# A change to a kernel

A Trainium2 kernel in raw Bass. Each change is traced through the code before it is run; then its result is given, and at the end why.

## The inputs

From the reference program:

~~~python
kernel_name = 'mk_adaln_ffn_d1_seqx_r8_534d3f'
~~~

The reference program's inputs, by name, type and shape:

~~~text
x: float32 [128, 32, 512]
cond_512: float32 [128, 64]
L0_cond_weights: float32 [4, 32, 32, 3]
L0_cond_biases: float32 [4, 32]
L0_cond_mod_w: float32 [4, 32, 64]
L0_cond_mod_b: float32 [4, 32]
L0_ffn_gate_w: float32 [16, 512]
L0_ffn_bias: float32 [16]
L0_ffn_Wg: float32 [16, 256, 512]
L0_ffn_Wu: float32 [16, 256, 512]
L0_ffn_Wd: float32 [16, 512, 256]
L0_ffn_Sg: float32 [256, 512]
L0_ffn_Su: float32 [256, 512]
L0_ffn_Sd: float32 [512, 256]
~~~

## The kernel

This version passes the check below. Parts that the changes do not touch are left out, as marked.

~~~python
from contextlib import ExitStack
import concourse.bass as bass
from concourse import mybir
P = 128
F32 = mybir.dt.float32
F32R = mybir.dt.float32r
BF16 = mybir.dt.bfloat16
I32 = mybir.dt.int32
U32 = mybir.dt.uint32
ALU = mybir.AluOpType
ACT = mybir.ActivationFunctionType
AX_X = mybir.AxisListType.X
def mk_adaln_ffn(nc, x, xq, styleT, taps, placed_taps, small, modT, gateT, Wup, Wdn, Sup, Sdn, out):
    B, C, L = x.shape
    NL, K = modT.shape[1], taps.shape[3]
    SD = styleT.shape[0]
    E, _, HC, I2 = Wup.shape
    I, H = I2 // 2, HC * P
    TOPK = 4
    T = B * C
    G = T // P
    NB = P // C
    IC = I // P
    JOB = 2 * P
    MAXJOBS = T // JOB
    assert 2 * MAXJOBS == T // P
    COLS = T // P
    PAD = 2 * P
    FIRST, SAME, UP, DOWN, NM = 0, 2, 4, 5, 8
    Q = P // C
    W = 2 * L // Q
    V = L // Q
    VP = xq.shape[3]
    STACKS = 4
    SCALE = 1.0 / float(C * K * K) ** 0.5
    assert L == 512 and H == L and C * NB == P and 2 * I == 512 and NL == 4 and K == 3
    JOBS = TOPK * T // JOB + E
    BK = (1 / 8, 3 / 8, 3 / 8, 1 / 8)
    UPK = tuple(2 * b for b in BK)
    PLACED_UP, PLACED_DOWN, PLACED = 4, 8, 20
    R = 4
    ROUNDS = G // R - 1
    LAST = R * ROUNDS
    assert G % R == 0 and R % 2 == 0
    LATE = 6
    FULL = ROUNDS - 1
    F = FULL * R
    ENDS = [(R, F + 1, F + 2, F + 3, 2, 0), (2, F + 4, F + 4, F + 5, 3, 0), (2, F + 5, F + 5, F + 6, 3, 2)]
    ENDS += [(1, F + 6, F + 6, F + 7, 0, 0), (1, F + 7, F + 7, F + 8, 1, 0), (2, F + 9, F + 9, F + 10, 0, 0)]
    NUMBERS = FULL - 1 + len(ENDS)
    assert sum(r[0] for r in ENDS) + (FULL - 1) * R == G
    x_rows = x.rearrange("b c l -> (b c) l")
    h_rows = nc.dram_tensor("h_rows", [T + PAD, H], F32, kind="Internal").ap()
    lists = nc.dram_tensor("lists", [P * E * COLS, 2], F32, kind="Internal").ap()
    with ExitStack() as ctx:
        def sb(name, shape, dt=F32):
            buffer = ctx.enter_context(nc.sbuf_tensor(name, shape, dt))
            size = 2 if dt == BF16 else 4
            for n in shape[1:]:
                size *= n
            if 0 < size % 64 <= 32:
                ctx.enter_context(nc.sbuf_tensor(f"{name}_gap", [P, 8], F32))
            return buffer
        def sem(name):
            return ctx.enter_context(nc.semaphore(name))
        bank = [ctx.enter_context(nc.psum_tensor(f"bank{i}", [P, 512], F32)) for i in range(8)]
        ident = sb("ident", [P, P])
        tri = sb("tri", [P, P], BF16)
        ones = sb("ones", [P, P], BF16)
# ... lines 70 to 98 left out
        gwt = sb("gwt", [P, HC, 2, E], F32R)
# ... lines 100 to 103 left out
        wup = [[sb(f"wup{b}_{x}", [P, HC, 2 * I], F32R) for x in ("hi", "lo")] for b in range(2)]
        wdn = [[sb(f"wdn{b}_{x}", [P, IC, H], F32R) for x in ("hi", "lo")] for b in range(2)]
# ... lines 106 to 114 left out
        t3 = sb("t3", [P, NB, W])
        t3f = sb("t3f", [P, NB])
        hrow = sb("hrow", [P, 2, NB, L // Q])
        orow = sb("orow", [P, 2, L])
        xt = [sb("xt_hi", [P, 2, HC, P], F32R), sb("xt_lo", [P, 2, HC, P], F32R)]
        sg = sb("sg", [P, 2, I])
        z = sb("z", [P, 2, I])
        zt = [sb("zt_hi", [P, 2, IC, P], F32R), sb("zt_lo", [P, 2, IC, P], F32R)]
        logit = sb("logit", [P, R, E])
        sig = sb("sig", [P, R, E])
        sc = sb("sc", [P, R, E])
        top = sb("top", [P, R, 8])
        topi = sb("topi", [P, R, 8], U32)
        topf = sb("topf", [P, R, TOPK])
        tsum = sb("tsum", [P, R])
        tsum2 = sb("tsum2", [P, R])
        trec = sb("trec", [P, R])
        hot = sb("hot", [P, R, TOPK, E])
        mask = sb("mask", [P, R + 1, E], BF16)
# ... lines 134 to 145 left out
        before = sb("before", [P, E + 1, E])
# ... lines 147 to 153 left out
        first = sb("first", [P, E + 1])
# ... lines 155 to 159 left out
        gid = sb("gid", [P, 2], I32)
        sid = sb("sid", [P, 2], I32)
        sid_next = sb("sid_next", [P, 2], I32)
        names = ("style_loaded taps_loaded placed_loaded0 placed_loaded1 placed_loaded2 bias_loaded gate_loaded iota_done consts_done dve_step mixed_ready pos_ready "
                 "s_psum wts_hi wts_lo dem_psum sqrt_done s_ready s2_ready scales_ready "
                 "raw_loaded w_hi w_lo fill_written "
                 "x_loaded0 x_loaded1  base_loaded0 base_loaded1 x0_hi x0_lo "
                 "l0_done l1_done l2_done l3_done t1_ready t2_ready t3_ready h_ready "
                 "x1_ready x1_stacked x2_ready x3_ready xt_t xt_hi xt_lo up_done sg_ready z_ready "
                 "logits_done sig_ready mask_ready prefix_done place_ready zt_t zt_hi zt_lo down_done "
                 "o_ready h_written0 h_written1 o_written0 o_written1 o_last scattered scattered0 scattered1 "
                 "lists_loaded count_done table_ready logit_ready "
                 "gather_id b_gathered0 b_gathered1 b_xt_t b_xt_hi b_xt_lo b_gate b_up b_sg b_z b_zt_hi b_zt_lo "
                 "b_down b_y scatter_id b_added0 b_added1 landed_pool landed_act landed_dve landed_pe landed_sp").split()
        S = {n: sem(n) for n in names}
        LANDS = {nc.gpsimd.engine: "pool", nc.scalar.engine: "act", nc.vector.engine: "dve", nc.tensor.engine: "pe"}
        def land(eng):
            eng.sem_inc(S[f"landed_{LANDS[eng.engine]}"], 1)
        def hi_passes(pe, dst, terms):
            for n, (lhs, rhs, data_moves) in enumerate(terms):
                for a in range(2):
                    r = pe.matmul(dst, lhs[a if data_moves else 0], rhs[0 if data_moves else a],
                                  start=n == 0 and a == 0, stop=False)
            return r
        def lo_passes(pe, dst, terms, last=True):
            for n, (lhs, rhs, data_moves) in enumerate(terms):
                r = pe.matmul(dst, lhs[0 if data_moves else 1], rhs[1 if data_moves else 0],
                              start=False, stop=last and n == len(terms) - 1)
            return r
        def in_lists(value, least, most):
            return nc.s_assert_within(value, least, most, skip_runtime_bounds_check_because=
                                      "an expert has at most MAXJOBS jobs, so its columns are its own in the lists")
# ... lines 192 to 199 left out
                    def one():
                        at = first_job(i, first, 1 - u)
                        end = eng.value_load(table[0:1, bass.ds(i, 1), 3], min_val=1, max_val=JOBS)
                        with eng.If(first + 1 < end):
                            other_jobs(first, end, at, 1 - u)
                        land(eng)
                        return end
# ... lines 207 to 211 left out
        MATRICES = ((placed, 0, FIRST, 2), (placed, 2, SAME, 2), (mixed, 0, UP, 1), (mixed, 1, DOWN, 3))
        def within(g, least, most):
            return not isinstance(g, int) or least <= g < most
        def half(g, it, u, back):
            return (g - back) // 2 if isinstance(g, int) else it * (R // 2) + (R + 1 + u - back) // 2
        def end_of(g, phase):
            for n, r in enumerate(ENDS):
                if isinstance(g, int) and r[phase] == g:
                    return FULL + n, r
            return None
        def settled(g, it, u):
            if isinstance(g, int):
                end = end_of(g, 3)
                return (end[1][0], end[0]) if end else (0, 0)
            return (R, it + 1) if u == 2 else (0, 0)
        def is_late(g):
            return isinstance(g, int) and G - LATE <= g - 2 < G
        def turned_out(g):
            n = g - (G + 2 - LATE) if isinstance(g, int) else -1
            if n < 0 or n == LATE - 1:
                return [a[:, 0] for a in xt]
            if n == 0:
                return [a[:, 1] for a in xt]
            if n == 1:
                return [xlate[:, a] for a in range(2)]
            if n == 2:
                parts = [a[:].rearrange("p b v -> p (b v)") for a in x0]
            elif n == 3:
                parts = [x1p[:, a].rearrange("p b v -> p (b v)") for a in range(2)]
            else:
                parts = [x1[:, a].rearrange("p b r v -> p (b r v)") for a in range(2)]
            return [a[:, 0:HC * P].rearrange("p (c t) -> p c t", c=HC) for a in parts]
        def bodies(eng, body, end):
            for g in range(R + 1):
                body(g, None, None)
            with eng.Fori(0, FULL - 1) as it:
                for u in range(R):
                    body(it * R + (R + 1 + u), it, u)
            for g in range(F + 1, end):
                body(g, None, None)
        LATE_UP, LATE_Z, LATE_DOWN = (6, 1), (0, 2), (5, 3)
# ... lines 253 to 269 left out
            def stack(g):
                sp.wait_ge(S["x1_ready"], g * 2 + 2)
                if not (isinstance(g, int) and g == 0):
                    sp.wait_ge(S["l1_done"], g * 2)
                for plane, to, part, rows, back in ((0, 1, 0, 3, 0), (0, 0, 3, 1, 1), (1, 0, 1, 3, 0), (1, 3, 0, 1, -1)):
                    dst = slice(max(back, 0), V + min(back, 0))
                    src = slice(max(-back, 0), V + min(-back, 0))
                    sp.dma_start(x1[C * to:C * (to + rows), :, :, plane, dst].rearrange("p a b u -> p (a b) u").bitcast(F32),
                                 x1p[C * part:C * (part + rows), :, :, src].rearrange("p a b u -> p (a b) u").bitcast(F32)).then_inc(S["x1_stacked"], 16)
# ... lines 279 to 303 left out
            def load_expert(number):
                sp.dma_start(wraw[:], Wup[bass.ds(number, 1)].rearrange("a p c i -> p (a c) i")).then_inc(S["raw_loaded"], 16)
                sp.dma_start(wdraw[:], Wdn[bass.ds(number, 1)].rearrange("a p c h -> p (a c) h")).then_inc(S["raw_loaded"], 16)
# ... lines 307 to 340 left out
            def scatter(home, r, done):
                land(pool)
                for k in range(TOPK):
                    pool.indirect_dma_start(
                        out=lists, out_offset=bass.IndirectOffsetOnAxis(ap=place[:, home, r, k:k + 1], axis=0),
                        in_=entry[:, home, r, k, :], in_offset=None).then_inc(S[done], 16)
            def full_round(number, it):
                settling = it * R + (R + 3)
                pool.wait_ge(S["place_ready"], number)
                for r in range(R):
                    if number is FULL:
                        if r:
                            pool.wait_ge(S["x3_ready" if r % 2 == 0 else "x2_ready"], (settling + r // 2 + r % 2) * 4 + 4)
                    elif r < R - 1:
                        pool.wait_ge(S["x2_ready"], (settling + 1 + r) * 4 + 4)
                    else:
                        pool.wait_ge(S["x3_ready"], (settling + r) * 4 + 4)
                    scatter(2, r, "scattered")
# ... lines 359 to 374 left out
            def column(i):
                return pool.value_load(table[0:1, bass.ds(i, 1), 1], min_val=0, max_val=(E - 1) * COLS)
            def gather(u):
                pool.indirect_dma_start(out=xg[:, u, :], out_offset=None, in_=h_rows,
                                        in_offset=bass.IndirectOffsetOnAxis(ap=gid[:, u:u + 1], axis=0)).then_inc(S[f"b_gathered{u}"], 16)
# ... lines 380 to 387 left out
            def add(u):
                pool.indirect_dma_start(out=out, out_offset=bass.IndirectOffsetOnAxis(ap=sid[:, u:u + 1], axis=0),
                                        in_=yb[:, u, :], in_offset=None, compute_op=ALU.add).then_inc(S[f"b_added{u}"], 16)
# ... lines 391 to 404 left out
            def job(j, here, ahead):
                for u in range(2):
                    pool.wait_ge(S[f"b_gathered{u}"], 16 * (j + 1))
                land(pool)
                pool.tensor_copy(gid[:], all_lists[:, bass.ds(ahead, 2), 0]).then_inc(S["gather_id"], 1)
                for u in range(2):
                    pool.wait_ge(S["gather_id"], j + 2)
                    pool.wait_ge(S["b_xt_t"], j * 2 + (1 + u))
                    land(pool)
                    gather(u)
                add_last(j)
                pool.tensor_copy(sid_next[:], all_lists[:, bass.ds(here, 2), 0]).then_inc(S["scatter_id"], 1)
# ... lines 417 to 434 left out
        def _(act):
            def weights_hi(n, b, c):
                dst = wup[b][0][:, c, :] if c < HC else wdn[b][0][:, c - HC, :]
                raw = wraw[:, c, :] if c < HC else wdraw[:, c - HC, :]
                if c == 0:
                    act.wait_ge(S["raw_loaded"], n * 32 + 32)
                act.activation(dst, raw, ACT.Copy).then_inc(S["w_hi"], 1)
            act.dma_start(smalls[:], small).then_inc(S["bias_loaded"], 16)
            act.dma_start(wtap[:].rearrange("i l o k -> i (l o k)"), taps.rearrange("i l o k -> i (l o k)")).then_inc(S["taps_loaded"], 16)
            act.dma_start(placed[:, 0:PLACED_UP], placed_taps[:, 0:PLACED_UP]).then_inc(S["placed_loaded0"], 16)
            def matrix_hi(n):
                src, at, to, m = MATRICES[n]
                act.activation(cwt[0][:, to:to + m], src[:, at:at + m], ACT.Copy).then_inc(S["wts_hi"], 1)
            act.wait_ge(S["placed_loaded0"], 16)
            for n in range(2):
                matrix_hi(n)
            def first_in(g, par, k):
                act.wait_ge(S[f"x_loaded{par}"], 16 * (k + 1))
                land(act)
                for b in range(NB):
                    r = act.activation(x0[0][:, b], xraw[:, par, b], ACT.Copy, scale=s[:, 0, bass.ds(g * NB + b, 1)])
                r.then_inc(S["x0_hi"], 1)
            def evac(g, samples, src, dst, l, done):
                for n, b in enumerate(samples):
                    r = act.activation(dst[:, n], src[:, n], ACT.Identity, scale=cA[:, l, bass.ds(g * NB + b, 1)],
                                       bias=cB[:, l, bass.ds(g * NB + b, 1)])
                r.then_inc(done, 1)
            def layer0(g):
                act.wait_ge(S["l0_done"], g + 1)
                if not (isinstance(g, int) and g == 0):
                    act.wait_ge(S["x1_ready"], g * 2)
                land(act)
                evac(g, range(NB), bank[0][:].rearrange("p (b v) -> p b v", b=NB), t1, 0, S["t1_ready"])
            def late_gate(n):
                act.wait_ge(S["up_done"], n + 1)
                act.wait_ge(S["z_ready"], max(n - 1, G - LATE))
                act.activation(sg[:, n % 2, :], bank[LATE_UP[n % 2]][:, 0:I], ACT.Sigmoid).then_inc(S["sg_ready"], 1)
            def body(g, it, u):
# ... lines 473 to 475 left out
                def scores():
                    end = end_of(g, 1)
                    many, seat = (end[1][0], end[1][5]) if end else (R, 0) if u == 0 else (0, 0)
                    if many:
                        act.wait_ge(S["logit_ready"], g - 1)
                        act.activation(sig[:, 0:many], logit[:, seat:seat + many], ACT.Sigmoid).then_inc(S["sig_ready"], 1)
                if within(g, 0, G - 1):
                    layer0(g + 1)
                for ph in range(2):
                    if ph == 1 and stage:
                        act.wait_ge(S["xt_t"], g - 1)
                        act.activation(turned_out(g)[0].rearrange("p q (b c) -> p q b c", b=NB),
                                       bank[4][:].rearrange("p (b q c) -> p q b c", b=NB, q=Q), ACT.Copy).then_inc(S["xt_hi"], 1)
                    if conv:
                        act.wait_ge(S["l1_done"], g * 2 + (ph + 1))
# ... lines 491 to 514 left out
                for ph in range(2):
                    if ph == 1 and shared:
                        act.wait_ge(S["zt_t"], g - 1)
                        act.activation(zt[0][:, 0].rearrange("p c t -> p (c t)"), bank[7][:, 0:I], ACT.Copy).then_inc(S["zt_hi"], 1)
                    if conv:
                        act.wait_ge(S["l2_done"], g * 2 + (ph + 1))
                        if not (first and g == 0):
                            act.wait_ge(S["x3_ready"], g * 4 - 2 + 2 * ph)
                        land(act)
                        evac(g, (2 * ph, 2 * ph + 1), bank[1 + ph][:].rearrange("p (b w) -> p b w", b=2),
                             t3[:, 2 * ph:2 * ph + 2, :], 2, S["t3_ready"])
                if conv:
                    scores()
                if first and g in (R - 1, R):
                    for c in range(HC + IC):
                        if c // 3 == g - (R - 1):
                            weights_hi(1, 1, c)
            act.wait_ge(S["s_ready"], 1)
            first_in(0, 0, 0)
            act.wait_ge(S["dem_psum"], 1)
            act.activation(dv[:].rearrange("p l g -> p (l g)"), bank[4][:, 0:NL * B], ACT.Sqrt,
# ... lines 536 to 542 left out
            act.wait_ge(S["gate_loaded"], 16)
            act.activation(gwt[:, :, 0, :], gnat[:], ACT.Copy).then_inc(S["wts_hi"], 1)
            for c in range(HC + IC):
                weights_hi(0, 0, c)
            act.wait_ge(S["scales_ready"], 2)
            bodies(act, body, G + 2)
            def late_z_in(n):
                act.wait_ge(S["zt_t"], n + 1)
                act.activation(zt[0][:, n % 2].rearrange("p c t -> p (c t)"), bank[LATE_Z[n % 2]][:, 0:I], ACT.Copy).then_inc(S["zt_hi"], 1)
            for n in range(G - LATE + 2, G):
                late_gate(n)
                late_z_in(n - 2)
            for n in range(G - 2, G):
                late_z_in(n)
            def turned_in(j, u):
                act.wait_ge(S["b_xt_t"], j * 2 + (u + 1))
                act.activation(xt[0][:, u].rearrange("p c t -> p (c t)"), bank[4 + u][:], ACT.Copy).then_inc(S["b_xt_hi"], 1)
            for u in range(2):
                turned_in(0, u)
            def job(j, ahead, b):
                def w(*chunks):
                    for c in chunks if ahead is not None else ():
                        weights_hi(ahead, 1 - b, c)
                def gate(c):
                    act.wait_ge(S["b_gate"], j * 2 + (c + 1))
                    act.activation(sg[:, c, :], bank[2 * c][:, 0:JOB], ACT.Sigmoid).then_inc(S["b_sg"], 1)
                def z_in(c):
                    act.wait_ge(S["b_z"], j * 2 + (c + 1))
                    act.activation(zt[0][:, :, c, :], z[:, c, :].rearrange("p (u t) -> p u t", u=2), ACT.Copy).then_inc(S["b_zt_hi"], 1)
                gate(0)
                w(0)
# ... lines 574 to 581 left out
            def first_job(i, first, b):
                job(first, i + 2, b)
            def other_jobs(first, end, at, b):
                with act.Fori(first + 1, end) as j:
                    job(j, None, b)
            routed(act, first_job, other_jobs)
        @block.vector
        def _(dve):
            count = [0]
            def link(ins):
                ins.then_inc(S["dve_step"], 1)
                count[0] += 1
                dve.wait_ge(S["dve_step"], count[0])
            dve.memset(zrow[:], 0.0)
            dve.memset(epsb[:], 1e-8)
            for a in range(2):
                dve.memset(x1[:, a, :, 0, 0].bitcast(F32), 0.0)
                dve.memset(x1[:, a, :, 1, V - 1].bitcast(F32), 0.0)
                dve.memset(x2[a][:, :, :, V:V + 2].bitcast(F32), 0.0)
                dve.memset(x3[a][:, 1, :, 0:1].bitcast(F32), 0.0)
            dve.memset(edge[:].rearrange("p b w -> p (b w)"), 0.0)
            link(dve.memset(mask[:, R, :], 0.0))
            dve.wait_ge(S["iota_done"], 9)
            link(dve.memset(all_lists[:].rearrange("p n w -> p (n w)"), 0.0))
            dve.tensor_copy(all_lists[:, :, 0].rearrange("p (n a) -> p n a", a=2),
                            pad_i[:].rearrange("p (n a) -> p n a", n=1).broadcast_to([P, E * COLS // 2, 2]))
            dve.memset(tsum[:], 0.0).then_inc(S["consts_done"], 1)
            dve.wait_ge(S["taps_loaded"], 16)
            link(dve.tensor_tensor(wsq[:].rearrange("i l o k -> i (l o k)"), wtap[:].rearrange("i l o k -> i (l o k)"),
                                   wtap[:].rearrange("i l o k -> i (l o k)"), ALU.mult))
            link(dve.reduce_sum(wsum[:].rearrange("i l o -> i (l o)"), wsq[:].rearrange("i l o k -> i (l o) k"), AX_X))
            dve.tensor_copy(wsqt[:], wsum[:].rearrange("i l (q o) -> i l q o", q=1).broadcast_to([C, NL, Q, C]))
# ... lines 614 to 619 left out
            def matrix_lo(n):
                src, at, to, m = MATRICES[n]
                dve.wait_ge(S["wts_hi"], n + 1)
                minus(cwt[1][:, to:to + m], src[:, at:at + m], cwt[0][:, to:to + m]).then_inc(S["wts_lo"], 1)
            def minus(lo, src, hi):
                return dve.tensor_tensor(lo, src, hi.bitcast(F32), ALU.subtract)
            def first_in(g, par):
                dve.wait_ge(S["x0_hi"], g + 1)
                for b in range(NB):
                    r = dve.scalar_tensor_tensor(out=x0[1][:, b], in0=xraw[:, par, b], scalar=s[:, 0, bass.ds(g * NB + b, 1)],
                                                 in1=x0[0][:, b].bitcast(F32), op0=ALU.mult, op1=ALU.subtract)
                r.then_inc(S["x0_lo"], 1)
# ... lines 632 to 634 left out
            def layer0(g):
                dve.wait_ge(S["t1_ready"], g + 1)
                if not (isinstance(g, int) and g == 0):
                    dve.wait_ge(S["x1_stacked"], g * (16 * STACKS))
                dve.tensor_copy(x1p[:, 0], t1[:]).then_inc(S["x1_ready"], 1)
                dve.wait_ge(S["x1_ready"], g * 2 + 1)
                minus(x1p[:, 1], t1[:], x1p[:, 0]).then_inc(S["x1_ready"], 1)
            dve.wait_ge(S["sqrt_done"], 1)
            def inverse(l):
                return dve.reciprocal(d[:, l:l + 2].rearrange("p l g -> p (l g)"), dv[:, l:l + 2].rearrange("p l g -> p (l g)"))
# ... lines 645 to 648 left out
            def mixture(to, m, at, weights, sem_name):
                dve.wait_ge(S[sem_name], 16)
                for n, weight in enumerate(weights):
                    term = placed[:, at + n * m:at + n * m + m].rearrange("p t m -> p (t m)")
                    mix = mixed[:, to:to + m].rearrange("p t m -> p (t m)")
                    if n == 0:
                        r = dve.tensor_scalar(mix, term, weight, None, ALU.mult)
                    else:
                        r = dve.scalar_tensor_tensor(out=mix, in0=term, scalar=weight, in1=mix, op0=ALU.mult, op1=ALU.add)
                    if n < len(weights) - 1:
                        link(r)
                r.then_inc(S["mixed_ready"], 1)
# ... lines 661 to 684 left out
            dve.wait_ge(S["wts_hi"], len(MATRICES) + 1)
            dve.tensor_tensor(gwt[:, :, 1, :], gnat[:], gwt[:, :, 0, :].bitcast(F32), ALU.subtract).then_inc(S["wts_lo"], 1)
            def weights_lo(n, b, c):
                dst = wup[b][1][:, c, :] if c < HC else wdn[b][1][:, c - HC, :]
                hi = wup[b][0][:, c, :] if c < HC else wdn[b][0][:, c - HC, :]
                raw = wraw[:, c, :] if c < HC else wdraw[:, c - HC, :]
                dve.wait_ge(S["w_hi"], n * (HC + IC) + (c + 1))
                dve.tensor_tensor(dst, raw, hi.bitcast(F32), ALU.subtract).then_inc(S["w_lo"], 1)
            base = [count[0], 0, None]
            def step(ins):
                base[1] += 1
                ins.then_inc(S["dve_step"], 1)
                dve.wait_ge(S["dve_step"], base[0] + base[1] if base[2] is None else base[2] + base[1])
            across = lambda a, n: a.rearrange("p r (a e) -> p r a e", a=1).broadcast_to([P, a.shape[1], n, a.shape[2]])
            every = lambda a, n: a.rearrange("p (a e) -> p a e", a=1).broadcast_to([P, n, a.shape[1]])
            def choose(number, many):
                dve.wait_ge(S["sig_ready"], number)
                step(dve.tensor_tensor(sc[:, 0:many], sig[:, 0:many], every(biasrow, many), ALU.add))
                land(dve)
                for r in range(many):
                    ins = dve.max(top[:, r], sc[:, r])
                step(ins)
                dve.reduce_sum(tsum[:, 0:many], top[:, 0:many, 0:TOPK], AX_X)
                for r in range(many):
                    ins = dve.max_index(topi[:, r], top[:, r], sc[:, r])
                step(ins)
            def mark(many):
                step(dve.tensor_copy(topf[:, 0:many], topi[:, 0:many, 0:TOPK]))
                dve.tensor_scalar(tsum2[:, 0:many], tsum[:, 0:many], 1e-20, None, ALU.add)
                step(dve.tensor_tensor(hot[:, 0:many].rearrange("p r k e -> p (r k) e"), every(iota_e[:], many * TOPK),
                                       topf[:, 0:many].rearrange("p r (k a) -> p (r k) a", a=1).broadcast_to([P, many * TOPK, E]), ALU.is_equal))
                dve.reciprocal(trec[:, 0:many], tsum2[:, 0:many])
                with nc.allow_low_precision(reason="zeros and ones"):
                    dve.reduce_sum(mask[:, 0:many], hot[:, 0:many].rearrange("p r k e -> p r e k"), AX_X).then_inc(S["mask_ready"], 1)
            def settle(number, many):
                dve.wait_ge(S["prefix_done"], number)
                with nc.allow_low_precision(reason="counts up to the number of groups"):
                    if many > 1:
                        step(dve.reduce_sum(msum[:], mask[:, 0:many].rearrange("p r e -> p e r"), AX_X))
                        dve.tensor_tensor(mask[:, R, :], mask[:, R, :], msum[:], ALU.add)
                    else:
                        dve.tensor_tensor(mask[:, R, :], mask[:, R, :], mask[:, 0, :], ALU.add)
                dve.tensor_tensor(pos[:, 0:many], bank[7][:, 0:many * E].rearrange("p (r e) -> p r e", r=many),
                                  every(region[:], many), ALU.add).then_inc(S["pos_ready"], 1)
            def places(number, home, seat, many, scatters):
                if scatters is not None:
                    dve.wait_ge(S[scatters[0]], scatters[1])
# ... lines 732 to 741 left out
                land(dve)
                dve.tensor_tensor(place[:, home, seat:seat + many], lane_i[:, 0:many], col_i[:, 0:many], ALU.add).then_inc(S["place_ready"], 1)
            def late_z(n):
                dve.wait_ge(S["sg_ready"], n + 1)
                dve.wait_ge(S["zt_t"], max(n - 1, G - LATE))
                step(dve.tensor_tensor(z[:, n % 2, :], sg[:, n % 2, :], bank[LATE_UP[n % 2]][:, 0:I], ALU.mult))
                dve.tensor_tensor(z[:, n % 2, :], z[:, n % 2, :], bank[LATE_UP[n % 2]][:, I:2 * I], ALU.mult).then_inc(S["z_ready"], 1)
            def last_round(number):
                many, _, _, _, home, seat = ENDS[number - FULL]
                if many == R:
                    scatters = ("scattered", (FULL - 1) * (16 * TOPK * R) + 16)
                else:
                    scatters = ("scattered0", 16 * TOPK) if number == NUMBERS else None
                places(number, home, seat, many, scatters)
            def body(g, it, u):
                conv, stage, early = within(g, 0, G), within(g, 2, G + 2), isinstance(g, int)
                shared = stage and not is_late(g)
                odd = g % 2 if early else (R + 1 + u) % 2
                many, number = settled(g, it, u)
                def gathered():
                    if stage:
                        dve.wait_ge(S["logits_done"], g - 1)
                        seat = (u - 1) % R if not early else (g - 2) % R if g - 2 < LAST else (g - 2 - LAST) // 3
                        dve.reduce_sum(logit[:, seat], bank[0][:, 0:2 * E].rearrange("p (a e) -> p e a", a=2),
                                       AX_X).then_inc(S["logit_ready"], 1)
                def routing():
                    if many and early:
                        last_round(number)
                    elif many:
                        places(number, 2, 0, many, ("scattered", it * (16 * TOPK * R) + 16))
                    if end_of(g, 1):
                        choose(end_of(g, 1)[0], end_of(g, 1)[1][0])
                    elif not early and u == 0:
                        choose(it + 1, R)
                    if end_of(g, 2):
                        mark(end_of(g, 2)[1][0])
                    elif not early and u == 1:
                        mark(R)
                if within(g, 0, G - 1):
                    layer0(g + 1)
                for ph in range(2):
                    if ph == 1 and stage:
                        dve.wait_ge(S["xt_hi"], g - 1)
                        hi, lo = [a.rearrange("p q (b c) -> p q b c", b=NB) for a in turned_out(g)]
                        dve.tensor_tensor(lo, bank[4][:].rearrange("p (b q c) -> p q b c", b=NB, q=Q),
                                          hi.bitcast(F32), ALU.subtract).then_inc(S["xt_lo"], 1)
                    if conv:
                        dve.wait_ge(S["t2_ready"], g * 2 + (ph + 1))
# ... lines 790 to 807 left out
                    routing()
                if within(g, 0, G - 2):
                    first_in(g + 2, odd)
                for ph in range(2):
                    if ph == 1 and shared:
                        dve.wait_ge(S["zt_hi"], g - 1)
                        dve.tensor_tensor(zt[1][:, 0].rearrange("p c t -> p (c t)"), bank[7][:, 0:I],
                                          zt[0][:, 0].rearrange("p c t -> p (c t)").bitcast(F32), ALU.subtract).then_inc(S["zt_lo"], 1)
                    if conv:
                        if ph == 1 and shared:
                            gathered()
                        two = slice(2 * ph, 2 * ph + 2)
                        below = slice(P // 2, P)
                        if ph == 1:
                            samples = bass.ds(g * NB, NB)
                            dve.wait_ge(S["l2_done"], g * 2 + 2)
                            step(dve.tensor_tensor(t3f[below], bank[3][below, 0:NB], cA[below, 2, samples], ALU.mult))
                            step(dve.tensor_tensor(t3f[below], t3f[below], cB[below, 2, samples], ALU.add))
                        dve.wait_ge(S["t3_ready"], g * 2 + (ph + 1))
                        step(dve.memset(t3[below, two, W - 1], 0.0))
                        planes = [x[:, :, two, 1:W // 2 + 1] for x in x3]
                        turned = t3[:, two, :].rearrange("p b (r i) -> p r b i", r=2)
                        if ph == 1:
                            dve.tensor_copy(x3[0][below, 1, :, 0], t3f[below])
                        dve.tensor_copy(planes[0], turned).then_inc(S["x3_ready"], 1)
                        dve.wait_ge(S["x3_ready"], g * 4 + (2 * ph + 1))
                        if ph == 1:
                            minus(x3[1][below, 1, :, 0], t3f[below], x3[0][below, 1, :, 0])
                        minus(planes[1], turned, planes[0]).then_inc(S["x3_ready"], 1)
                if shared:
                    dve.wait_ge(S["down_done"], g - 1)
                    dve.wait_ge(S[f"base_loaded{odd}"], half(g, it, u, 2) * 16 + 16)
                    if not (early and g < 4):
                        dve.wait_ge(S[f"o_written{odd}"], half(g, it, u, 2) * 16)
                    dve.tensor_tensor(orow[:, odd, :], xbase[:, odd, :], bank[5][:], ALU.add).then_inc(S["o_ready"], 1)
                if conv:
                    routing()
                if early and g in (R - 1, R):
                    for c in range(HC + IC):
                        if c // 3 == g - (R - 1):
# ... lines 848 to 864 left out
            def late_z_in(n):
                dve.wait_ge(S["zt_hi"], n + 1)
                dve.tensor_tensor(zt[1][:, n % 2].rearrange("p c t -> p (c t)"), bank[LATE_Z[n % 2]][:, 0:I],
                                  zt[0][:, n % 2].rearrange("p c t -> p (c t)").bitcast(F32), ALU.subtract).then_inc(S["zt_lo"], 1)
            def late_out(n):
                dve.wait_ge(S["down_done"], n + 1)
                dve.wait_ge(S[f"base_loaded{n % 2}"], n // 2 * 16 + 16)
                dve.wait_ge(S[f"o_written{n % 2}"], n // 2 * 16)
                dve.tensor_tensor(orow[:, n % 2, :], xbase[:, n % 2, :], bank[LATE_DOWN[n % 2]][:], ALU.add).then_inc(S["o_ready"], 1)
            def last_places():
                settle(NUMBERS, ENDS[-1][0])
                last_round(NUMBERS)
# ... lines 877 to 879 left out
            def jobs_of_experts():
                dve.wait_ge(S["count_done"], 1)
                dve.tensor_copy(cnt[:, 1:E], bank[7][:, 1:E])
                step(dve.tensor_scalar(cnt[:, 0:1], bank[7][:, 0:1], 1.0, None, ALU.max))
                step(dve.tensor_tensor(over[:], wide(cnt[:]), thresh[:].rearrange("p (a m) -> p a m", a=1).broadcast_to([P, E, E]), ALU.is_gt))
                dve.tensor_tensor(spread[:, 1], before[:], rows(some), ALU.mult)
                step(dve.reduce_sum(njobs[:], over[:], AX_X))
                dve.reduce_sum(rank[:], spread[:, 1], AX_X)
                step(dve.tensor_tensor(spread[:, 0], before[:], rows(njobs[:]), ALU.mult))
                dve.reduce_sum(job0[:], spread[:, 0], AX_X)
# ... lines 890 to 923 left out
            dve.wait_ge(S["lists_loaded"], 16)
            def turned_in(j, u):
                dve.wait_ge(S["b_xt_hi"], j * 2 + (u + 1))
                dve.tensor_tensor(xt[1][:, u].rearrange("p c t -> p (c t)"), bank[4 + u][:],
                                  xt[0][:, u].rearrange("p c t -> p (c t)").bitcast(F32), ALU.subtract).then_inc(S["b_xt_lo"], 1)
            for u in range(2):
                turned_in(0, u)
            def job(j, ahead, b, at):
                def w(*chunks):
                    for c in chunks if ahead is not None else ():
                        weights_lo(ahead, 1 - b, c)
                def glu(c):
                    dve.wait_ge(S["b_sg"], j * 2 + (c + 1))
                    dve.tensor_tensor(z[:, c, :], sg[:, c, :], bank[2 * c][:, 0:JOB], ALU.mult).then_inc(S["dve_step"], 1)
                    dve.wait_ge(S["b_up"], j * 2 + (c + 1))
                    dve.wait_ge(S["dve_step"], j * 2 + (count[0] + c + 1))
                    dve.tensor_tensor(z[:, c, :], z[:, c, :], bank[2 * c + 1][:, 0:JOB], ALU.mult).then_inc(S["b_z"], 1)
                def z_in(c):
                    dve.wait_ge(S["b_zt_hi"], j * 2 + (c + 1))
                    minus(zt[1][:, :, c, :], z[:, c, :].rearrange("p (u t) -> p u t", u=2), zt[0][:, :, c, :]).then_inc(S["b_zt_lo"], 1)
                def weighted(u):
                    dve.wait_ge(S["b_down"], j * 2 + (u + 1))
                    dve.wait_ge(S[f"b_added{u}"], 16 * (j + 2))
                    dve.tensor_scalar(yb[:, u, :], bank[6 + u][:], all_lists[:, bass.ds(at + u, 1), 1], None,
                                      ALU.mult).then_inc(S["b_y"], 1)
# ... lines 949 to 959 left out
            def first_job(i, first, b):
                at = dve.value_load(table[0:1, bass.ds(i, 1), 1], min_val=0, max_val=(E - 1) * COLS)
                job(first, i + 2, b, at)
                return at
            def other_jobs(first, end, at, b):
                with dve.Fori(first + 1, end) as j:
                    job(j, None, b, in_lists((j - first) * 2 + at, 0, E * COLS - 2))
            routed(dve, first_job, other_jobs)
        @block.tensor
        def _(pe):
# ... lines 970 to 977 left out
            def up(parts, b):
                return [([x[:, c, :] for x in parts], [w[:, c, :] for w in wup[b]], False) for c in range(HC)]
            def down(u, b):
                return [([x[:, u, c, :] for x in zt], [w[:, c, :] for w in wdn[b]], False) for c in range(IC)]
            def turn_z(u, dst):
                for c in range(IC):
                    r = pe.transpose(dst[:, P * c:P * c + P], z[:, u, P * c:P * c + P], ident[:])
                return r
            def columns(m, rows, data):
                return [w[0:rows, m, :] for w in cwt], [data(a) for a in range(2)], True
            def layer0(g):
                if isinstance(g, int) and g == 0:
                    pe.wait_ge(S["wts_lo"], 1)
                else:
                    pe.wait_ge(S["t1_ready"], g)
                dst = bank[0][:].rearrange("p (b v) -> p b v", b=NB)
                same = [columns(FIRST + m, P, lambda a: x0[a][:, :, m:m + V]) for m in range(2)]
                pe.wait_ge(S["x0_hi"], g + 1)
                hi_passes(pe, dst, same)
                pe.wait_ge(S["x0_lo"], g + 1)
                lo_passes(pe, dst, same).then_inc(S["l0_done"], 1)
            def prefix(number, many):
                pe.wait_ge(S["mask_ready"], number)
                if isinstance(number, int) and number > FULL:
                    pe.wait_ge(S["pos_ready"], number - 1)
                pe.matmul(bank[7][:, 0:many * E], tri[:], mask[:, 0:many], start=True, stop=False)
                for r in range(many):
                    if r:
                        pe.matmul(bank[7][:, r * E:many * E], ones[:], mask[:, 0:many - r], start=False, stop=False)
                    ins = pe.matmul(bank[7][:, r * E:r * E + E], ones[:], mask[:, R], start=False, stop=r == many - 1)
                ins.then_inc(S["prefix_done"], 1)
            def logits(g):
                if within(g, 2, G - 1):
                    pe.wait_ge(S["t1_ready"], g + 2)
                else:
                    pe.wait_ge(S["logit_ready"], g - 2)
                hi, lo = turned_out(g)
                for c in range(HC):
                    if c == HC - 1:
                        for d_ in range(HC):
                            pe.matmul(bank[0][:, 0:E], lo[:, d_, :], gwt[:, d_, 0, :], start=False, stop=False)
                    r = pe.matmul(bank[0][:, 0:2 * E], hi[:, c, :], gwt[:, c].rearrange("p a e -> p (a e)"),
                                  start=c == 0, stop=c == HC - 1)
                r.then_inc(S["logits_done"], 1)
            def late_up(n):
                if n < G - LATE + 2:
                    pe.wait_ge(S["t3_ready"], 2 * G)
                pe.wait_ge(S["z_ready"], max(n - 1, G - LATE))
                terms = up(turned_out(n + 2), 0)
                hi_passes(pe, bank[LATE_UP[n % 2]][:], terms)
                lo_passes(pe, bank[LATE_UP[n % 2]][:], terms).then_inc(S["up_done"], 1)
            def body(g, it, u):
                conv, stage, early = within(g, 0, G), within(g, 2, G + 2), isinstance(g, int)
                shared = stage and not is_late(g)
                odd = g % 2 if early else (R + 1 + u) % 2
                if within(g, 0, G - 1):
                    if within(g, 3, G + 1):
                        pe.wait_ge(S["logit_ready"], g - 2)
                    layer0(g + 1)
                if stage:
                    pe.wait_ge(S["h_ready"], g - 1)
                    if not (early and g == 2):
                        pe.wait_ge(S["xt_lo"], g - 2)
                    for c in range(HC):
                        r = pe.transpose(bank[4][:, P * c:P * c + P], hrow[:, odd, c, :], ident[:])
                    r.then_inc(S["xt_t"], 1)
                if early and g == G + 1:
                    late_up(G - LATE + 1)
                if conv:
                    if early and g == 0:
                        pe.wait_ge(S["wts_lo"], len(MATRICES) + 1)
                        pe.wait_ge(S["sqrt_done"], 1)
                        pe.wait_ge(S["iota_done"], 9)
# ... lines 1051 to 1073 left out
                if many:
                    pe.wait_ge(S["zt_lo"], min(g - 2, G - LATE) if early else g - 2)
                    prefix(number, many)
                if is_late(g):
# ... lines 1078 to 1089 left out
                if conv:
                    for ph in range(2):
# ... lines 1092 to 1108 left out
                        lo_passes(pe, dst, here, last=False)
                        for r in range(2):
                            ins = lo_passes(pe, dst[:, :, r], following[r], last=r == 1)
                        ins.then_inc(S["l2_done"], 1)
                if shared:
                    pe.wait_ge(S["z_ready"], g - 1)
                    if many:
                        pe.wait_ge(S["pos_ready"], number)
                    turn_z(0, bank[7]).then_inc(S["zt_t"], 1)
                    logits(g)
                    pe.wait_ge(S["zt_hi"], g - 1)
                    if not (early and g == 2):
                        pe.wait_ge(S["o_ready"], g - 2)
                    hi_passes(pe, bank[5][:], down(0, 0))
                    pe.wait_ge(S["zt_lo"], g - 1)
                    lo_passes(pe, bank[5][:], down(0, 0)).then_inc(S["down_done"], 1)
            layer0(0)
            bodies(pe, body, G + 2)
            def late_turn(n):
                if n < G - LATE + 2:
                    pe.wait_ge(S["logit_ready"], G)
                pe.wait_ge(S["zt_lo"], n - 1)
                pe.wait_ge(S["z_ready"], n + 1)
                turn_z(n % 2, bank[LATE_Z[n % 2]]).then_inc(S["zt_t"], 1)
            def late_down(n):
                if n < G - LATE + 2:
                    pe.wait_ge(S["h_ready"], G)
                pe.wait_ge(S["o_ready"], max(n - 1, G - LATE))
                pe.wait_ge(S["zt_hi"], n + 1)
                hi_passes(pe, bank[LATE_DOWN[n % 2]][:], down(n % 2, 0))
                pe.wait_ge(S["zt_lo"], n + 1)
                lo_passes(pe, bank[LATE_DOWN[n % 2]][:], down(n % 2, 0)).then_inc(S["down_done"], 1)
            for n in range(G - LATE + 2, G):
                late_up(n)
# ... lines 1143 to 1148 left out
                if n == G - LATE + 3:
                    pe.wait_ge(S["pos_ready"], NUMBERS)
                    pe.matmul(bank[7][:, 0:E], ones[:], mask[:, R], start=True, stop=True).then_inc(S["count_done"], 1)
            late_down(G - 3)
            for n in range(G - 2, G):
                late_turn(n)
                late_down(n)
            def turn_in(j, u):
                pe.wait_ge(S[f"b_gathered{u}"], 16 * (j + 1))
                if isinstance(j, int):
                    pe.wait_ge(S["o_ready"], G)
                else:
                    pe.wait_ge(S["b_xt_lo"], j * 2 + (u - 1))
                for c in range(HC):
                    r = pe.transpose(bank[4 + u][:, P * c:P * c + P], xg[:, u, P * c:P * c + P], ident[:])
                r.then_inc(S["b_xt_t"], 1)
# ... lines 1165 to 1169 left out
                def up_turned(col):
                    return [([w[:, c, col:col + P] for w in wup[b]], [x[:, c] for x in tokens], True) for c in range(HC)]
# ... lines 1172 to 1199 left out
            def first_job(i, first, b):
                job(first, i + 2, b)
            def other_jobs(first, end, at, b):
                with pe.Fori(first + 1, end) as j:
                    job(j, None, b)
            routed(pe, first_job, other_jobs)
def _laid_out(inputs):
# ... lines 1207 to 1209 left out
    NB = P // x.shape[1]
    E, I, H = Wg.shape
# ... lines 1212 to 1214 left out
    B, C, L = x.shape
    Q, V = P // C, C * x.shape[2] // P
# ... lines 1217 to 1220 left out
    NL, _, _, K = cw.shape
    def place(src, tap):
        a = np.zeros((Q, C, Q, C), cw.dtype)
        for q in range(Q):
            for j in range(Q):
                if 0 <= tap(q, j) < K:
                    a[j, :, q, :] = src[:, :, tap(q, j)]
        return a.reshape(P, P)
    turned = cw.transpose(0, 2, 1, 3)
# ... lines 1230 to 1233 left out
    small = np.concatenate([np.tile(inputs["L0_cond_mod_b"].T, (Q, 1)), np.tile(inputs["L0_cond_biases"].T, (Q, 1)),
                            np.tile(inputs["L0_ffn_bias"], (P, 1))], 1)
# ... lines 1236 to 1249 left out
def kernel(**inputs):
# ... lines 1251 to 1256 left out
    for name, laid in _laid_out({n: _np.asarray(a) for n, a in inputs.items()}).items():
        a = _np.ascontiguousarray(laid)
        arrays[f"in_{name}"] = a
        args.append(nc.dram_tensor(f"in_{name}", a.shape, _mybir.dt.from_np(a.dtype), kind="ExternalInput").ap())
    B, C, L = inputs["x"].shape
    out = nc.dram_tensor("out_rows", [B * C + 256, L], _mybir.dt.float32, kind="ExternalOutput").ap()
# ... lines 1263 to 1266 left out
~~~

## The check

Each version is built for the chip and then run in the instruction-level simulator with its race detector on. The run must end, and the outputs must be finite and agree with the reference within bounds. A version can fail by a data race, a semaphore race, a deadlock, NaN or inf, wrong values, a read of memory that it has not written, or a refusal by the build. The simulator fills memory that was never written with NaN and refuses most reads of bytes that still belong to an earlier tile.

## Change 1, to the kernel above

~~~diff
--- before.py
+++ after.py
@@ -121,6 +121,7 @@
         z = sb("z", [P, 2, I])
         zt = [sb("zt_hi", [P, 2, IC, P], F32R), sb("zt_lo", [P, 2, IC, P], F32R)]
         logit = sb("logit", [P, R, E])
+        turned = sb("turned", [P, P])
         sig = sb("sig", [P, R, E])
         sc = sb("sc", [P, R, E])
         top = sb("top", [P, R, 8])
@@ -166,7 +167,7 @@
                  "x_loaded0 x_loaded1  base_loaded0 base_loaded1 x0_hi x0_lo "
                  "l0_done l1_done l2_done l3_done t1_ready t2_ready t3_ready h_ready "
                  "x1_ready x1_stacked x2_ready x3_ready xt_t xt_hi xt_lo up_done sg_ready z_ready "
-                 "logits_done sig_ready mask_ready prefix_done place_ready zt_t zt_hi zt_lo down_done "
+                 "logits_turned turned_in logits_done sig_ready mask_ready prefix_done place_ready zt_t zt_hi zt_lo down_done "
                  "o_ready h_written0 h_written1 o_written0 o_written1 o_last scattered scattered0 scattered1 "
                  "lists_loaded count_done table_ready logit_ready "
                  "gather_id b_gathered0 b_gathered1 b_xt_t b_xt_hi b_xt_lo b_gate b_up b_sg b_z b_zt_hi b_zt_lo "
@@ -523,6 +524,11 @@
                         land(act)
                         evac(g, (2 * ph, 2 * ph + 1), bank[1 + ph][:].rearrange("p (b w) -> p b w", b=2),
                              t3[:, 2 * ph:2 * ph + 2, :], 2, S["t3_ready"])
+                if shared:
+                    act.wait_ge(S["logits_turned"], g - 1)
+                    if not (first and g == 2):
+                        act.wait_ge(S["logits_done"], g - 2)
+                    act.activation(turned[0:2 * E], bank[4][0:2 * E, P:2 * P], ACT.Copy).then_inc(S["turned_in"], 1)
                 if conv:
                     scores()
                 if first and g in (R - 1, R):
@@ -601,6 +607,7 @@
                 dve.memset(x3[a][:, 1, :, 0:1].bitcast(F32), 0.0)
             dve.memset(edge[:].rearrange("p b w -> p (b w)"), 0.0)
             link(dve.memset(mask[:, R, :], 0.0))
+            dve.memset(turned[:], 0.0)
             dve.wait_ge(S["iota_done"], 9)
             link(dve.memset(all_lists[:].rearrange("p n w -> p (n w)"), 0.0))
             dve.tensor_copy(all_lists[:, :, 0].rearrange("p (n a) -> p n a", a=2),
@@ -762,7 +769,7 @@
                     if stage:
                         dve.wait_ge(S["logits_done"], g - 1)
                         seat = (u - 1) % R if not early else (g - 2) % R if g - 2 < LAST else (g - 2 - LAST) // 3
-                        dve.reduce_sum(logit[:, seat], bank[0][:, 0:2 * E].rearrange("p (a e) -> p e a", a=2),
+                        dve.reduce_sum(logit[:, seat], bank[4][:, 0:2 * E].rearrange("p (a e) -> p e a", a=2),
                                        AX_X).then_inc(S["logit_ready"], 1)
                 def routing():
                     if many and early:
@@ -814,8 +821,6 @@
                         dve.tensor_tensor(zt[1][:, 0].rearrange("p c t -> p (c t)"), bank[7][:, 0:I],
                                           zt[0][:, 0].rearrange("p c t -> p (c t)").bitcast(F32), ALU.subtract).then_inc(S["zt_lo"], 1)
                     if conv:
-                        if ph == 1 and shared:
-                            gathered()
                         two = slice(2 * ph, 2 * ph + 2)
                         below = slice(P // 2, P)
                         if ph == 1:
@@ -835,6 +840,7 @@
                             minus(x3[1][below, 1, :, 0], t3f[below], x3[0][below, 1, :, 0])
                         minus(planes[1], turned, planes[0]).then_inc(S["x3_ready"], 1)
                 if shared:
+                    gathered()
                     dve.wait_ge(S["down_done"], g - 1)
                     dve.wait_ge(S[f"base_loaded{odd}"], half(g, it, u, 2) * 16 + 16)
                     if not (early and g < 4):
@@ -1001,24 +1007,32 @@
                 if isinstance(number, int) and number > FULL:
                     pe.wait_ge(S["pos_ready"], number - 1)
                 pe.matmul(bank[7][:, 0:many * E], tri[:], mask[:, 0:many], start=True, stop=False)
-                for r in range(many):
-                    if r:
-                        pe.matmul(bank[7][:, r * E:many * E], ones[:], mask[:, 0:many - r], start=False, stop=False)
-                    ins = pe.matmul(bank[7][:, r * E:r * E + E], ones[:], mask[:, R], start=False, stop=r == many - 1)
-                ins.then_inc(S["prefix_done"], 1)
+                for r in range(1, many):
+                    pe.matmul(bank[7][:, r * E:many * E], ones[:], mask[:, 0:many - r], start=False, stop=False)
+                pe.matmul(bank[7][:, 0:many * E].rearrange("p (r e) -> p r e", r=many), ones[:],
+                          mask[:, R:R + 1].broadcast_to([P, many, E]), start=False, stop=True).then_inc(S["prefix_done"], 1)
+            LOGITS, TURNED = bank[4][:, 0:2 * E], bank[4][0:2 * E, P:2 * P]
             def logits(g):
-                if within(g, 2, G - 1):
-                    pe.wait_ge(S["t1_ready"], g + 2)
-                else:
-                    pe.wait_ge(S["logit_ready"], g - 2)
                 hi, lo = turned_out(g)
                 for c in range(HC):
                     if c == HC - 1:
                         for d_ in range(HC):
-                            pe.matmul(bank[0][:, 0:E], lo[:, d_, :], gwt[:, d_, 0, :], start=False, stop=False)
-                    r = pe.matmul(bank[0][:, 0:2 * E], hi[:, c, :], gwt[:, c].rearrange("p a e -> p (a e)"),
+                            pe.matmul(LOGITS[:, 0:E], lo[:, d_, :], gwt[:, d_, 0, :], start=False, stop=False)
+                    r = pe.matmul(LOGITS, hi[:, c, :], gwt[:, c].rearrange("p a e -> p (a e)"),
                                   start=c == 0, stop=c == HC - 1)
                 r.then_inc(S["logits_done"], 1)
+            def turned_logits():
+                hi, lo = [a[:, 0] for a in xt]
+                for c in range(HC):
+                    if c == HC - 1:
+                        for d_ in range(HC):
+                            pe.matmul(TURNED[0:E], gwt[:, d_, 0, :], lo[:, d_, :], start=False, stop=False)
+                    r = pe.matmul(TURNED, gwt[:, c].rearrange("p a e -> p (a e)"), hi[:, c, :],
+                                  start=c == 0, stop=c == HC - 1)
+                r.then_inc(S["logits_turned"], 1)
+            def turn_logits(g):
+                pe.wait_ge(S["turned_in"], g - 1)
+                pe.transpose(bank[4][:, 0:P], turned[:], ident[:]).then_inc(S["logits_done"], 1)
             def late_up(n):
                 if n < G - LATE + 2:
                     pe.wait_ge(S["t3_ready"], 2 * G)
@@ -1031,13 +1045,12 @@
                 shared = stage and not is_late(g)
                 odd = g % 2 if early else (R + 1 + u) % 2
                 if within(g, 0, G - 1):
-                    if within(g, 3, G + 1):
-                        pe.wait_ge(S["logit_ready"], g - 2)
                     layer0(g + 1)
                 if stage:
                     pe.wait_ge(S["h_ready"], g - 1)
                     if not (early and g == 2):
                         pe.wait_ge(S["xt_lo"], g - 2)
+                        pe.wait_ge(S["logit_ready"], g - 2)
                     for c in range(HC):
                         r = pe.transpose(bank[4][:, P * c:P * c + P], hrow[:, odd, c, :], ident[:])
                     r.then_inc(S["xt_t"], 1)
@@ -1115,13 +1128,14 @@
                     if many:
                         pe.wait_ge(S["pos_ready"], number)
                     turn_z(0, bank[7]).then_inc(S["zt_t"], 1)
-                    logits(g)
+                    turned_logits()
                     pe.wait_ge(S["zt_hi"], g - 1)
                     if not (early and g == 2):
                         pe.wait_ge(S["o_ready"], g - 2)
                     hi_passes(pe, bank[5][:], down(0, 0))
                     pe.wait_ge(S["zt_lo"], g - 1)
                     lo_passes(pe, bank[5][:], down(0, 0)).then_inc(S["down_done"], 1)
+                    turn_logits(g)
             layer0(0)
             bodies(pe, body, G + 2)
             def late_turn(n):
~~~

### Trace

1. The hunks in order.
 - `turned` is a new [P, P] F32 SBUF buffer.
 - Semaphores `logits_turned` and `turned_in` are added.
 - ACT body, when `shared`: copies `bank[4][0:2E, P:2P]` into `turned[0:2E]`.
 - DVE prologue: memset of `turned`.
 - `gathered` reads `bank[4][:, 0:2E]` instead of bank 0.
 - For shared rounds `gathered()` moves from inside ph 1 to just before the `down_done` wait.
 - `prefix` merges its `many` carry matmuls into one with a broadcast operand.
 - `logits` writes bank 4 and loses its `t1_ready`/`logit_ready` waits. `turned_logits` and `turn_logits` are new.
 - PE body: the `logit_ready` g-2 wait moves from before `layer0` to before the transposes into bank 4. Shared rounds call the two new functions.

2. Names. Does `turned = t3[...]` in DVE's `body` shadow the buffer? It is local to `body`, while the memset sits in the enclosing function, so the memset takes the SBUF buffer. ACT's printed body lines do not assign the name, and PE's `turn_logits` reads the outer one. In `_laid_out` it belongs to another function. The name is harmless in the printed lines.

3. Who writes `turned` before the PE transpose reads all 128 rows? Rows 0:2E come from ACT. Rows 2E:P come from the memset, which precedes linked DVE instructions and everything behind `xt_lo`. ACT's first overwrite, at g=2, waits `logits_turned` >= 1. PE reaches that only after `z_ready` >= 1, a DVE increment later than the memset. No unwritten byte enters the transpose.

4. Arithmetic. `TURNED` gets `gwt[:, c].T @ hi[:, c]`, shape [2E, 128], summed over four c. The lo matmuls add `gwt hi.T @ lo` to rows 0:E. The old form gave tokens by 2E with the same products. Transposing `turned` puts tokens on partitions and 2E in columns 0:2E; the reduce then adds the two halves as before. The c=0 matmul has start=True over all 2E rows, so its zero region covers the lo rows' quadrants too. Operands are F32R on both sides, the output has 128 columns in one bank, and the F32 transpose pairs with `ident` as for `hrow`. ACT may read PSUM. Values agree.

5. Bank 4 within one round, g=2.
 - PE transposes h and increments `xt_t` to 1. ACT copies hi (`xt_hi` 1), and DVE subtracts (`xt_lo` 1).
 - Could `turned_logits` overwrite columns P:2P while DVE still reads? PE first waits `z_ready` >= 1. DVE issues `xt_lo` in ph 1 as a read of bank 4, and the matmuls on `lo` need it. The exact wait before the shared up matmuls is in an omitted part, but the old `logits` had no inner wait on `xt_lo` and read `lo`, so a wait on `xt_lo` >= g-1 must precede it. That same wait orders the bank reads.
 - ACT reads after `logits_turned` >= 1, and PE writes bank 4 again only after `turned_in` >= 1. The down matmuls in between use bank 5, so PE and ACT do not meet in a bank.
 - DVE reads after `logits_done` >= 1.

6. Next round, g=3. PE waits `xt_lo` >= 1 and `logit_ready` >= 1 before writing bank 4; DVE's reduce of round 2 is the first `logit_ready`. ACT overwrites `turned` after `logits_done` >= 1, by which time PE's transpose has read it. For g = 10 inside the loop, the values are `logit_ready` 8, `logits_turned` 9, `logits_done` 8 for the overwrite and 9 for the gather. Each counter rises once per round, so counts match.

7. Deadlock in a shared round. PE: l2, `z_ready`, `zt_t`, turned logits, `zt_hi`, bank 5, `zt_lo`, then `turned_in`. ACT gives `zt_hi` in ph 1, then evacuates l2 (already issued by PE; its `x3_ready` g*4 comes from the previous round), then does the copy. DVE gives `zt_lo` and x3, whose inputs are `l2_done` and `t3_ready`, then waits `logits_done`. ACT `scores` waits `logit_ready` >= g-1, and DVE reaches that before `choose` waits on `sig_ready`. Every arrow points backwards; leaving `gathered` in its old spot is not needed. The logit seat is still read by `scores` before DVE passes `choose`, so its overwrite next round stays ordered.

8. Late rounds, g = G-4 to G+1. `shared` is false, so ACT skips the copy and `logits(g)` increments `logits_done` directly; the total stays one per round. `logits` writes bank 4 columns 0:2E and reads `lo`, so the `xt_lo` wait that it needs also covers DVE's read of the bank. Its removed waits guarded bank 0, which it no longer touches. For g = G and G+1 the `logit_ready` g-2 wait now stands before the transposes instead of at `logits`. It asks only for DVE's round g-1 gather, fed by PE's round g-1. The placement of that late gather is in omitted lines of `body`; nothing printed makes it depend on PE's next round.

9. Bank 4 and bank 0 users later. `late_turn` writes bank 0 after `logit_ready` >= G. DVE has passed its `t1_ready` G wait by then, so ACT's last bank 0 read is finished. Layer 3 appears to use bank 3, since `late_down` waits `h_ready` G for it. `turn_in(0, u)` writes bank 4 after `o_ready` >= G, later on DVE than the last gather. Both banks are free when reused.

10. Removed wait before `layer0(g+1)`: it kept the bank 0 gather apart from the next conv. `layer0` still waits `t1_ready` for ACT's read, the only remaining reader of bank 0 in the conv rounds.

11. `prefix`. For many=4 the old loop added `ones @ mask[R]` to each of four E-wide slices; the new output [P, 4, E] with `mask[:, R:R+1]` broadcast does the same in one matmul. The loop from 1 keeps the shifted adds. many=1 leaves the tri matmul and a [P, 1, E] add. Width is at most 4E, already written by the start matmul, so bits are set. DVE updates `mask[R]` only after `prefix_done`. A zero step occurs only on the read operand. Counts are integers and exact.

12. Space grows by 512 bytes per partition; the total cannot be formed from the printed lines. The semaphore list stays near one hundred, below the 256 on the core (the Trainium skill's "Key Constraints"), of which some are reserved.

13. Forecast: no fault found. The riskiest new access is PE rewriting bank 4 at each stage beside DVE's moved gather; `pe.wait_ge(S["logit_ready"], g - 2)` before the transposes closes it, and `turned_in` closes ACT's side. Residual doubt is the omitted late rounds and the space total.

Verdict before the run: it passes the check (chance of passing: 87 in 100).

### Result

The version passed the check. It also gave the right result on a Trainium2 chip.

## Why change 1 passed

A near version failed with a data race:

~~~text
PsumBankConflict: PSUM bank conflict (core 0): Activation READ(bank7) and the earlier PE WRITE(bank7) both use PSUM bank 7, partitions 0-31, and nothing orders them: the earlier instruction is PE instruction #157 and engine Activation is only synchronized with PE instructions through #149.
Prior Instruction I-5159 :  PE Matmult out=[dt.float32@bank7_set+256:[[512, 32], [1, 128]]] in=[dt.float32r@xt_hi_set+384:[[1024, 128], [1, 128]], dt.float32r@gwt_set+96:[[128, 128], [1, 32]]] start_tensor_calc=False stop_tensor_calc=True tile_size=(128, 32) tile_position=(0, 0)  update:S[logits_turned]++1
[cut]
~~~

From that version to this one (the hunks that bear on the fault; 3 others are left out):

~~~diff
--- before.py
+++ after.py
@@ -529,5 +529,5 @@
                     if not (first and g == 2):
                         act.wait_ge(S["logits_done"], g - 2)
-                    act.activation(turned[0:2 * E], bank[7][0:2 * E, 256:256 + P], ACT.Copy).then_inc(S["turned_in"], 1)
+                    act.activation(turned[0:2 * E], bank[4][0:2 * E, P:2 * P], ACT.Copy).then_inc(S["turned_in"], 1)
                 if conv:
                     scores()
@@ -1012,8 +1012,6 @@
                 pe.matmul(bank[7][:, 0:many * E].rearrange("p (r e) -> p r e", r=many), ones[:],
                           mask[:, R:R + 1].broadcast_to([P, many, E]), start=False, stop=True).then_inc(S["prefix_done"], 1)
-            LOGITS, TURNED = bank[7][:, 384:384 + 2 * E], bank[7][0:2 * E, 256:256 + P]
+            LOGITS, TURNED = bank[4][:, 0:2 * E], bank[4][0:2 * E, P:2 * P]
             def logits(g):
-                if within(g, 3, G + 2):
-                    pe.wait_ge(S["logit_ready"], g - 2)
                 hi, lo = turned_out(g)
                 for c in range(HC):
~~~

The easiest place to break is where `turned_logits` writes between `turn_z(0, bank[7]).then_inc(S["zt_t"], 1)` and `pe.wait_ge(S["zt_hi"], g - 1)`. At that point ACT may be copying `bank[7][:, 0:I]` into `zt[0]`, released by `zt_t` alone.

The near version had `TURNED = bank[7][0:2 * E, 256:256 + P]`. Its message fits that copy. The `logits_turned` matmul is PE #157, and ACT is synchronized through #149. With HC = 4 the function issues 4 + 4 = 8 matmuls, and 149 + 8 = 157, so #149 is likely the last `zt_t` transpose. The message does not name the ACT instruction. The `turned_in` copy waits `logits_turned`, so it is not the likely one. Disjoint columns do not help, because the PSUM page's rule is per bank and quadrant.

The line that keeps this right is `LOGITS, TURNED = bank[4][:, 0:2 * E], bank[4][0:2 * E, P:2 * P]`. Bank 4's earlier readers are the ACT `xt_hi` and DVE `xt_lo` copies. Both end before `z_ready` can reach g-1, since z needs the up product of those operands. The next round's transposes into bank 4 wait `logit_ready` g-2. That gather follows `logits_done`, which follows `turned_in`.

The trace in hindsight. The forecast was right. Step 5 decided it: bank 4's readers are finished before `turned_logits`, and PE awaits `turned_in` before writing there again. It did not contrast this with bank 7, whose ACT reader is still open at that point.

Step 8 is incomplete in "For g = G and G+1 the `logit_ready` g-2 wait": the old `logits` took that branch from g = G-1, so the rounds are G-1, G and G+1.

Step 5's wait on `xt_lo` and step 8's late gather rest on left-out lines, and step 9's "appears to use bank 3" is a guess. The pass settles the space doubt of step 12 and shows no conflict in the late rounds; the chip gave the right result too.

To carry over. When a PE result is moved to another PSUM bank, list every other engine's reads and writes of that bank and quadrant still open at the point of issue, disjoint columns included, and find what orders each against the PE write.
